# Carry sums: bias contribution moved from extra matmul rows to a small per-column vector computation, with channel renumbering and overlapped first projections

A Trainium2 kernel in raw Bass for eight cores, reviewed for correctness before it was run.

## The reference

~~~python
import numpy as np
import jax
import jax.numpy as jnp
def _softmax(x, axis=-1):
    return jax.nn.softmax(x, axis=axis)
def _gelu(x):
    return jax.nn.gelu(x, approximate=True)
def _silu(x):
    return jax.nn.silu(x)
def _sigmoid(x):
    return jax.nn.sigmoid(x)
def _layernorm(x, axis=-1, eps=1e-5):
    m = jnp.mean(x, axis=axis, keepdims=True)
    v = jnp.var(x, axis=axis, keepdims=True)
    return (x - m) / jnp.sqrt(v + eps)
def _scatter_add(tgt, idx, src, axis=0):
    return tgt.at[idx].add(src)
def _segment_sum(src, seg, n):
    return jax.ops.segment_sum(src, seg, n)
kernel_name = 'mk_prb_d1_jaxref_1024_67583b'
def setup_inputs(seed: int = 0):
    np.random.seed(seed)
    _w = jnp.asarray
    def _L0_attn_setup():
        import jax, jax.numpy as jnp
        import numpy as np
        B, S, D = (4, 4096, 1024)
        key = jax.random.key(seed)
        ks = jax.random.split(key, 7)
        scale = 1.0 / np.sqrt(D)
        return {'x': jax.random.normal(ks[0], (B, S, D), dtype=jnp.float32), 'Wk': jax.random.normal(ks[1], (D, D), dtype=jnp.float32) * scale, 'bk': jax.random.normal(ks[2], (D,), dtype=jnp.float32) * scale, 'Wv': jax.random.normal(ks[3], (D, D), dtype=jnp.float32) * scale, 'bv': jax.random.normal(ks[4], (D,), dtype=jnp.float32) * scale, 'Wq': jax.random.normal(ks[5], (D, D), dtype=jnp.float32) * scale, 'bq': jax.random.normal(ks[6], (D,), dtype=jnp.float32) * scale}
    _L0_attn_in = _L0_attn_setup()
    def _L0_ffn_setup():
        import jax, jax.numpy as jnp
        import numpy as np
        import math
        D_IN = 1024
        FEATURES = (4096, 4096, 1024)
        BATCH, SEQ = (8, 2048)
        def _conn_dense(kernel_bool, x):
            w = jnp.where(kernel_bool, jnp.float32(1.0), jnp.float32(-1.0))
            return x @ w
        key = jax.random.key(seed)
        kx, kk0, kk1, kk2 = jax.random.split(key, 4)
        x = jax.random.normal(kx, (BATCH, SEQ, D_IN), dtype=jnp.float32)
        k0 = jax.random.randint(kk0, (2 * D_IN, FEATURES[0]), 0, 2).astype(jnp.bool_)
        k1 = jax.random.randint(kk1, (FEATURES[0], FEATURES[1]), 0, 2).astype(jnp.bool_)
        k2 = jax.random.randint(kk2, (FEATURES[1], FEATURES[2]), 0, 2).astype(jnp.bool_)
        s0 = jnp.asarray(1.0 / math.sqrt(2 * D_IN), dtype=jnp.float32)
        s1 = jnp.asarray(1.0 / math.sqrt(FEATURES[0]), dtype=jnp.float32)
        s2 = jnp.asarray(1.0 / math.sqrt(FEATURES[1]), dtype=jnp.float32)
        return {'x': x, 'k0': k0, 'k1': k1, 'k2': k2, 's0': s0, 's1': s1, 's2': s2}
    _L0_ffn_in = _L0_ffn_setup()
    _d = {
        "L0_attn_x": _L0_attn_in["x"],
        "L0_attn_Wk": _L0_attn_in["Wk"],
        "L0_attn_bk": _L0_attn_in["bk"],
        "L0_attn_Wv": _L0_attn_in["Wv"],
        "L0_attn_bv": _L0_attn_in["bv"],
        "L0_attn_Wq": _L0_attn_in["Wq"],
        "L0_attn_bq": _L0_attn_in["bq"],
        "L0_ffn_k0": _L0_ffn_in["k0"],
        "L0_ffn_k1": _L0_ffn_in["k1"],
        "L0_ffn_k2": _L0_ffn_in["k2"],
        "L0_ffn_s0": _L0_ffn_in["s0"],
        "L0_ffn_s1": _L0_ffn_in["s1"],
        "L0_ffn_s2": _L0_ffn_in["s2"],
    }
    _x0 = _d["L0_attn_x"]
    _d["L0_attn_x"] = jax.random.normal(jax.random.fold_in(jax.random.key(seed), 1), (4, 8192, 1024), dtype=_x0.dtype)
    del _x0
    return _d
def reference(L0_attn_x, L0_attn_Wk, L0_attn_bk, L0_attn_Wv, L0_attn_bv, L0_attn_Wq, L0_attn_bq, L0_ffn_k0, L0_ffn_k1, L0_ffn_k2, L0_ffn_s0, L0_ffn_s1, L0_ffn_s2):
    def _L0_attn_ref(x, Wk, bk, Wv, bv, Wq, bq):
        import jax, jax.numpy as jnp
        import numpy as np
        B, S, D = (4, 4096, 1024)
        k = jnp.fft.fft(x @ Wk.T + bk)
        v = jnp.fft.fft(x @ Wv.T + bv)
        q = jnp.fft.fft(x @ Wq.T + bq)
        inv_q = jnp.conj(q)
        kv = jnp.cumsum(k * v, axis=1)
        queried = kv * inv_q
        nrm = jnp.sqrt(jnp.sum(jnp.abs(queried) ** 2, axis=-1, keepdims=True))
        queried = queried / (1e-09 + nrm)
        d = x.shape[-1]
        return jnp.real(jnp.fft.ifft(queried)) / np.sqrt(d).astype(np.float32)
    def _L0_ffn_ref(x, k0, k1, k2, s0, s1, s2):
        import jax, jax.numpy as jnp
        import numpy as np
        import math
        D_IN = 1024
        FEATURES = (4096, 4096, 1024)
        BATCH, SEQ = (8, 2048)
        def _conn_dense(kernel_bool, x):
            w = jnp.where(kernel_bool, jnp.float32(1.0), jnp.float32(-1.0))
            return x @ w
        h = jnp.concatenate([x, -x], axis=-1)
        h = s0 * _conn_dense(k0, h)
        h = jax.nn.relu(h) * 2
        h = s1 * _conn_dense(k1, h)
        h = jax.nn.relu(h) * 2
        h = s2 * _conn_dense(k2, h)
        return h
    x = L0_attn_x
    xn = _layernorm(x, axis=-1)
    x = x + _L0_attn_ref(xn, L0_attn_Wk, L0_attn_bk, L0_attn_Wv, L0_attn_bv, L0_attn_Wq, L0_attn_bq) + _L0_ffn_ref(xn, L0_ffn_k0, L0_ffn_k1, L0_ffn_k2, L0_ffn_s0, L0_ffn_s1, L0_ffn_s2)
    return x
~~~

## The kernel before

This version passed the check below.

Parts that the change does not touch are left out, as marked.

~~~python
import math
import numpy as np
import ml_dtypes
from contextlib import ExitStack
import concourse.bass as bass
import concourse.mybir as mybir
from concourse.bass_utils import run_bass_kernel_spmd
from concourse.alu_op_type import AluOpType as OP
F32 = mybir.dt.float32
BF16 = mybir.dt.bfloat16
U8 = mybir.dt.uint8
U16 = mybir.dt.uint16
F16 = mybir.dt.float16
F8 = mybir.dt.float8e4
AF = mybir.ActivationFunctionType
BF = ml_dtypes.bfloat16
D = 1024
NB = 512
NMB = 4
NDK = 8
TST = 512
NTC = 4
NST = 8
TC = NST * TST
# ... lines 25 to 28 left out
PROJ = ("kR", "kI", "vR", "vI", "qR", "qI")
N_LN = 2 * NST
def ln_own(t):
    return t + NST
X_WIDE = (NST + 1) * NTC
def x_slot(c):
    return c % 10 if c < X_WIDE else (c - X_WIDE) % 6
def x_before(c):
    same = [e for e in range(c) if x_slot(e) == x_slot(c)]
    return len(same), same[-1] if same else None
N_FOLD = 12
W_BUF = (0, 1, 2, 3, 4, 0, 1, 2, 3, 4, 2, 3)
def w_before(n):
    same = [m for m in range(n) if W_BUF[m] == W_BUF[n]]
    return len(same), same[-1] if same else None
CH_BCOL = 32
CH_BROW = 33
CH_SCOL = 53
CH_CARRY = 54
CH_OWN = 55
CH_END = CH_OWN + 24 * NST
def ch_fold(n):
    return 4 * n + (5 if n >= 8 else 0)
def ch_own(t, i):
    return CH_OWN + 24 * t + i
def cols(mb, ri):
    at = mb // 2 * 512 + ri * 256 + mb % 2 * 128
    return slice(at, at + 128)
GRAM_A = ((0, 0, 512, 0, 0), (0, 512, 1024, 0, 512),
          (1, 128, 640, 1, 0), (1, 640, 1024, 1, 512), (7, 896, 1024, 1, 896),
          (2, 256, 768, 3, 0), (2, 768, 1024, 3, 512), (6, 768, 1024, 3, 768))
GRAM_B = ((4, 512, 1024, 2, 0), (3, 384, 896, 2, 512))
GRAM_C = ((3, 896, 1024, 0, 0), (5, 640, 1024, 0, 128))
LOWER = (((7, 0, 0), (6, 1, 0), (2, 1, 768)), ((5, 0, 0), (3, 0, 640), (4, 1, 0), (1, 1, 512)))
GSCALE = 2.0 ** -8
ORDER = ("P1", "P2", "P6", "P5", "P7", "P4", "P3")
BANK = {"P1": 0, "P6": 0, "P7": 0, "P4": 0, "P2": 1, "P5": 2, "P3": 2}
OPENS = ("P1", "P2", "P5")
LAYERS = [(0, 0), (1, 0)]
# ... lines 68 to 70 left out
PAIRS = (4, 4, 1)
CHUNKS = (28, 56, 14)
# ... lines 73 to 79 left out
N_STEP, N_QUAD, N_CHUNK = _s, _q, _c
RING = 6
C1 = 2.0 ** -8
def step_of(layer, t, pair, prod, q):
    return STEP0[(layer, t)] + 14 * pair + 2 * ORDER.index(prod) + q
def layer_end(layer, t):
# ... lines 86 to 92 left out
PROD_AT = {"P1": 0, "P2": 1, "P4": 2, "P7": 3, "P5": 4, "P3": 5, "P6": 6}
# ... lines 94 to 101 left out
UNITS = ([(0, mh, m) for mh in range(4) for m in range(2)]
# ... lines 103 to 105 left out
N_TERN, FIRST_UNITS = 8, 6
# ... lines 107 to 112 left out
SUM_SPOTS = {p: _u + i for i, p in enumerate(_places[:-1])}
SPOTS = {p: _u + i for i, p in enumerate(_places[1:])}
assert _u + len(SPOTS) == len(UNITS)
TERN = (0, 0, 0, 1, 0, 1, 0, 1)
TERN_BEFORE = [max((x for x in range(u) if TERN[x] == TERN[u]), default=-1) for u in range(N_TERN)]
LATE = ((), (0,), (1,), (2, 3))
def host_consts():
    e = np.arange(512)[:, None].astype(np.float64)
    trig = np.zeros((2, 512, 512))
    G = np.zeros((NMB, 2, 128, 512))
# ... lines 123 to 136 left out
def build_nc():
    nc = bass.Bass("TRN2", target_bir_lowering=False)
    x_own = nc.dram_tensor("x_own", [TC, D], F32, kind="ExternalInput")
    x_extra = nc.dram_tensor("x_extra", [TC, D], F32, kind="ExternalInput")
    Wmat = nc.dram_tensor("Wmat", [N_FOLD, 128, NDK * 256], F32, kind="ExternalInput")
    bvec = nc.dram_tensor("bvec", [128, 3 * NDK], F32, kind="ExternalInput")
    kraw = nc.dram_tensor("kraw", [HALF0[-1], 128, 4 * 1024], U8, kind="ExternalInput")
    s0r = nc.dram_tensor("s0r", [128, 1], F32, kind="ExternalInput")
    s1r = nc.dram_tensor("s1r", [128, 1], F32, kind="ExternalInput")
    s2r = nc.dram_tensor("s2r", [128, 1], F32, kind="ExternalInput")
    maskr = nc.dram_tensor("maskr", [128, 1], F32, kind="ExternalInput")
    trigm = nc.dram_tensor("trigm", [D, 512], BF16, kind="ExternalInput")
    Gm = nc.dram_tensor("Gm", [D, 512], BF16, kind="ExternalInput")
    identm = nc.dram_tensor("identm", [128, 128], BF16, kind="ExternalInput")
    xn_dram = nc.dram_tensor("xn_dram", [TC, D], F16, kind="Internal")
    xnt_dram = nc.dram_tensor("xnt_dram", [NST, 128, NDK * TST], F16, kind="Internal")
    partial_dram = nc.dram_tensor("partial_dram", [TC, D], BF16, kind="Internal")
    w0c = nc.dram_tensor("w0c", [4, 7, 128, 2 * 4 * 256], F8, kind="Internal")
    w1c = nc.dram_tensor("w1c", [8, 7, 128, 16 * 256], F8, kind="Internal")
    w2c = nc.dram_tensor("w2c", [7, 2, 128, 8 * 512], F8, kind="Internal")
    out = nc.dram_tensor("out", [TC, D], F32, kind="ExternalOutput")
    es = ExitStack()
    def sem(name):
        return es.enter_context(nc.semaphore(name))
    def sb(name, shape, dt):
        return es.enter_context(nc.sbuf_tensor(name, shape, dt))
# ... lines 163 to 240 left out
    pd = [es.enter_context(nc.psum_tensor(f"pd{i}", [128, 1024], F32))
# ... lines 242 to 245 left out
    def layout(part, *specs):
        made, pos = {}, 0
        with ExitStack() as stack:
            for at, name, shape, dt, size in specs:
                if at * 1024 > pos:
                    stack.enter_context(nc.sbuf_tensor(f"gap_{part}_{at}", [128, at * 1024 - pos], U8))
                made[name] = stack.enter_context(nc.sbuf_tensor(name, shape, dt))
                pos = (at + size) * 1024
        return made
    la = layout("a",
                *[(4 * i, f"xring{i}", [128, D], F32, 4) for i in range(6)],
                *[(24 + 4 * i, f"wsd{i}", [128, 8 * 256], BF16, 4) for i in range(2)],
                *[(8 + 4 * i, f"xring{i}", [128, D], F32, 4) for i in range(6, 10)],
                (48, "trig", [128, 8 * 512], BF16, 8),
                (56, "xn_x", [128, 32 * D], F16, 64),
                *[(120 + 16 * i, "A" + p, [128, NDK * D], BF16, 16) for i, p in enumerate("kvq")],
                (168, "xn_f0", [128, NDK * TST], F16, 8),
                *[(176 + 8 * i, f"wtmp{i}", [128, 8 * 256], F32, 8) for i in range(2)])
    lb = layout("b",
                (32, "gram", [128, NDK * D], F16, 16),
                *[(48 + 4 * i, f"prod{i}", [128, 2 * D], BF16, 4) for i in range(2)],
                *[(56 + 2 * i, f"xav{i}", [128, D], BF16, 2) for i in range(2)],
                (80, "brow_k", [1, D], BF16, 2), (82, "brow_v", [1, D], BF16, 2),
                (84, "srow", [1, D], F16, 2), (86, "t16", [1, 512], BF16, 1),
                (192, "xn_t0", [128, NTC * D], F16, 8),
                (200, "xsum", [128, D], F32, 4), (204, "xsum_h", [128, D], F16, 2))
    lc = layout("c",
                (24, "z0", [128, NMB * D], BF16, 8),
                *[(32 + 2 * i, f"u{i}", [128, D], BF16, 2) for i in range(2)],
                *[(36 + 2 * i, f"y{i}", [128, D], BF16, 2) for i in range(2)],
                *[(40 + 2 * i, f"kv{i}", [128, D], BF16, 2) for i in range(2)],
                (44, "tern1", [128, 4 * 1024], U8, 4),
                (48, "z1", [128, NMB * D], BF16, 8),
                *[(56 + 6 * i, f"proj{i}", [128, 3 * D], BF16, 6) for i in range(NMB)],
                *[(80 + 2 * i, f"eo{i}", [128, D], BF16, 2) for i in range(4)],
                (88, "squares", [128, D], BF16, 2),
                (92, "sG", [128, 8 * 512], BF16, 8),
                (100, "xn_t", [128, NTC * D], F16, 8),
                *[(108 + 4 * i, f"w8s{i}", [128, 4 * 1024], F8, 4) for i in range(2)],
                (116, "tern0", [128, 4 * 1024], U8, 4),
                (176, "xn_f1", [128, NDK * TST], F16, 8),
                *[(184 + 4 * i, f"raw{i}", [128, 4 * 1024], U8, 4) for i in range(2)],
                *[(192 + 4 * i, f"sums{i}", [128, 4 * 1024], U8, 4) for i in range(2)],
                *[(200 + 3 * i, f"w8q{i}", [128, 3 * 1024], F8, 3) for i in range(2)])
    lw = layout("w", *[(8 * i, f"wtmp{i + 2}", [128, 8 * 256], F32, 8) for i in range(3)])
    ld = layout("d",
                *[(4 * i, f"ring{i}", [128, 4096], F8, 4) for i in range(RING)],
                *[(24 + q, f"b12_{q}", [128, 512], F16, 1) for q in range(2)],
                *[(26 + 2 * q, f"snap2_{q}", [128, 512], F32, 2) for q in range(2)],
                *[(32 + 8 * i, f"r1{p}", [128, 16 * 256], F16, 8) for i, p in enumerate(ORDER)],
                (88, "part3", [128, D], BF16, 2),
                (90, "xtP4", [128, 4 * 256], F16, 2),
                (100, "xn_b", [128, NDK * TST], F16, 8),
                *[(116 + 2 * i, f"xt{p}", [128, 4 * 256], F16, 2) for i, p in enumerate(("P6", "P7"))],
                *[(120 + 8 * i, f"r0{p}", [128, 16 * 256], F16, 8) for i, p in enumerate(ORDER)],
                *[(176 + 4 * i + 2 * q, f"snap{i}_{q}", [128, 512], F32, 2) for i in range(2) for q in range(2)],
                *[(184 + 4 * i, f"xa{i}", [128, D], F32, 4) for i in range(4)],
                *[(200 + 2 * i, f"part{i}", [128, D], BF16, 2) for i in range(3)])
    xring = [la[f"xring{i}"] for i in range(10)]
    wsd, wtmp, trig, xn_x = [la["wsd0"], la["wsd1"]], [la["wtmp0"], la["wtmp1"]], la["trig"], la["xn_x"]
    wtmp += [lw["wtmp2"], lw["wtmp3"], lw["wtmp4"]]
    sA = {p: la["A" + p] for p in "kvq"}
    xn_f = [la["xn_f0"], lc["xn_f1"]]
    raw_t = [lc["raw0"], lc["raw1"]]
    gram, prod, xav = lb["gram"], [lb["prod0"], lb["prod1"]], [lb["xav0"], lb["xav1"]]
    brow, srow, t16 = {"k": lb["brow_k"], "v": lb["brow_v"]}, lb["srow"], lb["t16"]
    z_t = [lc["z0"], lc["z1"]]
    u_t, y_t, kv_t = ([lc[f"{n}{i}"] for i in range(2)] for n in ("u", "y", "kv"))
    proj = [lc[f"proj{i}"] for i in range(NMB)]
    eo_t = [lc[f"eo{i}"] for i in range(4)]
    squares, sG, xn_t = lc["squares"], lc["sG"], lc["xn_t"]
    ring = [ld[f"ring{i}"] for i in range(RING)]
    b12 = [ld["b12_0"], ld["b12_1"]]
    snap = [[ld[f"snap{i}_{q}"] for q in range(2)] for i in range(3)]
    r0 = {p: ld["r0" + p] for p in ORDER}
# ... lines 321 to 324 left out
    w8q, w8s = [lc["w8q0"], lc["w8q1"]], [lc["w8s0"], lc["w8s1"]]
    xsum, xsum_h = lb["xsum"], lb["xsum_h"]
    def own_block(t):
        return xn_t if t else lb["xn_t0"]
    def layer_scale(layer):
        return (s_scales[:, 8:9], s_scales[:, 4:5], 1.0)[layer]
# ... lines 331 to 346 left out
    def _(sync):
# ... lines 348 to 352 left out
        def transpose_own(t):
            sync.wait_ge(s_xnw, 16 * (t + 1))
            if t >= 2:
                sync.wait_ge(s_mm, ch_own(t - 2, 23) + 1)
                sync.wait_ge(s_xts[t % 2], 16 * (t // 2))
            elif t == 1:
                sync.wait_ge(s_wsd, 7)
            for dk in range(NDK):
                sync.dma_start(
                    xn_f[t % 2][:, dk * TST:(dk + 1) * TST],
                    xn_dram.ap()[t * TST:(t + 1) * TST, dk * 128:(dk + 1) * 128],
                    transpose=True).then_inc(s_xnt[t % 2], 16)
        def store_transposed(t):
            sync.wait_ge(s_xnt[t % 2], 16 * 8 * (t // 2 + 1))
            sync.dma_start(xnt_dram.ap()[t], xn_f[t % 2][:]).then_inc(s_xts[t % 2], 16)
        def load_w(n):
# ... lines 369 to 373 left out
        for c in range(24):
            load_x(sync, c)
        sync.dma_start(trig[:], trigm.ap().rearrange("(k p) m -> p k m", p=128)).then_inc(s_const, 16)
        sync.dma_start(ident_t[:], identm.ap()).then_inc(s_const, 16)
        sync.dma_start(braw[:], bvec.ap()).then_inc(s_bias, 16)
# ... lines 379 to 430 left out
    def _(te):
        def free_bank(n):
            if n >= 4:
                te.wait_ge(s_ev, n - 3)
            return singles[n % 4]
        def gram_blocks(group, tb):
            xb = xn_x[:, tb * D:(tb + 1) * D]
            for g, (i, lo, hi, pair, at) in enumerate(group):
                mm = te.matmul(pd[pair][:, at:at + hi - lo], xb[:, i * 128:(i + 1) * 128], xb[:, lo:hi],
                               start=(tb == 0 and at % 512 == 0), stop=(tb == 31), skip_group_check=True)
                if tb == 31 and (g + 1 == len(group) or group[g + 1][3] != pair):
                    mm.then_inc(s_gram, 1)
        for tb in range(32):
            te.wait_ge(s_xn, tb + 1)
# ... lines 445 to 450 left out
        def fold(n):
            te.wait_ge(s_wsd, n + 1)
            ch = ch_fold(n)
            for dm in range(2):
                for eo in range(2):
                    bank = free_bank(ch)
                    for ek in range(4):
                        at = eo * 1024 + ek * 256 + dm * 128
                        mm = te.matmul(bank, wsd[n % 2][:, at:at + 128],
                                       trig[:, (eo * 4 + ek) * 512:(eo * 4 + ek + 1) * 512],
                                       start=(ek == 0), stop=(ek == 3))
                    mm.then_inc(s_mm, 1)
                    ch += 1
        bk = bsd[:].rearrange("p (e b k) -> p e b k", e=2, b=3)
        def bias_columns():
            te.wait_ge(s_bsd, 1)
            bank = free_bank(CH_BCOL)
            for mb in range(NMB):
                for ri in range(2):
                    for ek in range(4):
                        eo = mb // 2
                        cs = cols(mb, ri)
                        at = eo * 2048 + ek * 512 - eo * 512
                        c = 3 * (2 * mb + ri)
                        mm = te.matmul(bank[:, c:c + 3], trig[:, at + cs.start:at + cs.stop], bk[:, eo, :, ek],
                                       start=(mb + ri + ek == 0), stop=(ek == 3), skip_group_check=True)
            mm.then_inc(s_mm, 1)
        def bias_rows():
            for b in range(2):
                for eo in range(2):
                    n = CH_BROW + 2 * b + eo
                    bank = free_bank(n)
                    for ek in range(4):
                        at = eo * 2048 + ek * 512
                        mm = te.matmul(bank[0:1, :], bk[:, eo, b, ek:ek + 1], trig[:, at:at + 512],
                                       start=(ek == 0), stop=(ek == 3))
                    mm.then_inc(s_mm, 1)
        def token_sums():
            te.wait_ge(s_xsh, 1)
            te.wait_ge(s_gv, 2)
            for h in range(2):
                at = pd[0][0:1, 512:1024] if h == 0 else pd[1][0:1, 0:512]
                te.matmul(at, one_t[:, 0:1], xsum_h[:, h * 512:(h + 1) * 512],
                          start=True, stop=True).then_inc(s_gram, 1)
        def lower_rows(rnd):
            for x in range(2):
                for j, pair, at in LOWER[rnd]:
                    if pair == x:
                        for i in range(j):
                            mm = te.matmul(pd[pair][:, at + i * 128: at + (i + 1) * 128],
                                           gram[:, i * D + j * 128: i * D + (j + 1) * 128],
                                           ident_t[:], start=True, stop=True)
                mm.then_inc(s_low, 1)
        te.wait_ge(s_const, 16 * 2)
        te.wait_ge(s_ga, 4)
        te.wait_ge(s_gv, 3)
        for n in range(4):
            fold(n)
        token_sums()
        for n in range(4, 8):
            fold(n)
        bias_columns()
        bias_rows()
        te.wait_ge(s_gv, 5)
        te.wait_ge(s_srow, 2)
        lower_rows(0)
        fold(8)
        fold(9)
        te.wait_ge(s_la, 1)
        te.wait_ge(s_lv, 2)
        lower_rows(1)
        fold(10)
        fold(11)
        bank = free_bank(CH_SCOL)
        for j in range(NDK):
            mm = te.matmul(bank[:, j:j + 1], srow[0:1, j * 128:(j + 1) * 128], one_t[0:1, 0:1],
                           start=True, stop=True)
        mm.then_inc(s_mm, 1)
        def project(t, i):
            p, ri = PROJ[i % 6]
            cs = cols(i // 6, "RI".index(ri))
            bank = free_bank(ch_own(t, i))
            for dk in range(NDK):
                mm = te.matmul(bank, sA[p][:, dk * D + cs.start: dk * D + cs.stop],
                               xn_f[t % 2][:, dk * TST:(dk + 1) * TST], start=(dk == 0), stop=(dk == NDK - 1))
            mm.then_inc(s_mm, 1)
        def carry_sums():
            acc = free_bank(CH_CARRY)
            def reduce(i):
                te.wait_ge(s_prod, i + 1)
                rows = slice(0, 128 if i < NDK else 1)
                for mb in range(NMB):
                    for ri in range(2):
                        cs = cols(mb, ri)
                        te.matmul(acc[:, 4 * ri + mb:4 * ri + mb + 1], prod[i % 2][rows, cs], one_t[rows, 0:1],
                                  start=(i + mb + ri == 0), stop=(i == NDK), skip_group_check=True)
                        mm = te.matmul(acc[:, 8 + mb:9 + mb], prod[i % 2][rows, D + cs.start:D + cs.stop],
                                       one_t[rows, 0:1], start=False, stop=(i == NDK and ri == 1),
                                       skip_group_check=True)
                mm.then_inc(s_red if i < NDK else s_mm, 1)
            te.wait_ge(s_la, 3)
            te.wait_ge(s_lv, 4)
            for i in range(NDK + 1):
                if i >= 2:
                    te.wait_ge(s_xav, i - 1)
                rows = slice(0, 128 if i < NDK else 1)
                for eo in range(2):
                    o = pd[i % 2][rows, eo * 512:(eo + 1) * 512]
                    for j in range(NDK):
                        w = gram[:, j * D + i * 128: j * D + (i + 1) * 128] if i < NDK else scol[:, j:j + 1]
                        te.matmul(o, w, sA["v"][:, j * D + eo * 512: j * D + (eo + 1) * 512],
                                  start=(j == 0), stop=False)
                    w = srow[0:1, i * 128:(i + 1) * 128] if i < NDK else t16[0:1, 0:1]
                    mm = te.matmul(o, w, brow["v"][0:1, eo * 512:(eo + 1) * 512], start=False, stop=True)
                mm.then_inc(s_q, 1)
                if i >= 1:
                    reduce(i - 1)
            reduce(NDK)
        def inverse(t, tci):
            q = 4 * t + tci
            te.wait_ge(s_z, NMB * (t + 1))
            if t == NST - 1:
                pair = pd[3]
                te.wait_ge(s_sq, q)
            else:
                pair = pd[q % 2]
                if q >= 2:
                    te.wait_ge(s_sq, q - 1)
            for eo in range(2):
                for x in range(4):
                    mb, ri = 2 * eo + x // 2, x % 2
                    at = mb * D + ri * 512 + tci * 128
                    mm = te.matmul(pair[:, eo * 512:(eo + 1) * 512], z_t[t % 2][:, at:at + 128],
                                   sG[:, (2 * mb + ri) * 512:(2 * mb + ri + 1) * 512],
                                   start=(x == 0), stop=(x == 3))
            mm.then_inc(s_ifft, 1)
        carry_sums()
        te.wait_ge(s_sg, 16)
        for t in range(NST):
            te.wait_ge(s_xnt[t % 2], 16 * 8 * (t // 2 + 1))
            for i in range(24):
                project(t, i)
                if t >= 1 and i in (17, 21):
                    for tci in range(2):
                        inverse(t - 1, tci + (2 if i == 21 else 0))
        for layer, t in LAYERS:
            if layer == 0:
                te.wait_ge(s_xnc, t + 1)
            elif layer == 1:
                te.wait_ge(s_r0, 8 * (t + 1))
            else:
                te.wait_ge(s_r1, 8 * (t + 1))
            for pair in range(PAIRS[layer]):
                for ip, prod_ in enumerate(ORDER):
                    for q in range(2):
                        quad = QUAD0[(layer, t)] + 2 * pair + q
                        bank = banks[BANK[prod_]][q]
                        if quad < 2 and prod_ in ("P1", "P2"):
                            te.wait_ge(s_sq, 4 * (NST - 1))
                        elif quad < 2 and prod_ == "P5":
                            te.wait_ge(s_ev, CH_END)
                        elif prod_ == "P1":
                            na, nvv = c21_before(quad - 1)
# ... lines 614 to 640 left out
                        else:
# ... lines 642 to 645 left out
                            for mi in range(2):
                                for kt in range(nk):
# ... lines 648 to 656 left out
                                    mm = te.matmul(
# ... lines 658 to 660 left out
                                        skip_group_check=True)
                        mm.then_inc(s_step, 1)
                if (layer, t) == (0, 0):
                    for tci in LATE[pair]:
                        inverse(NST - 1, tci)
    @block.scalar
    def _(sc):
# ... lines 668 to 672 left out
        def normalize(L):
# ... lines 674 to 692 left out
            for j in range(NTC):
# ... lines 694 to 696 left out
                if c >= X_WIDE + 1 and c + 5 < NTC * N_LN:
                    load_x(sc, c + 5)
        def evict(n, dst, src, **kw):
            sc.wait_ge(s_mm, n + 1)
            sc.activation(dst, src, AF.Identity if kw else AF.Copy, **kw).then_inc(s_ev, 1)
        def convert(dst, src, scale, bias):
            at = 10 + (-4, -3, -1, 1).index(bias)
            return sc.activation(dst, src, AF.Identity, scale=scale, bias=s_scales[:, at:at + 1], saturate=False)
        def prepare_quarters(u):
# ... lines 706 to 710 left out
            convert(w8q[u % 2][:, 2048:3072], t[:, 2048:3072], -1.0, 1).then_inc(s_pa0, 1)
        def prepare(u):
            scale = 2.0 if UNITS[u][0] else 1.0
            sc.wait_ge(s_pd, u + 1)
# ... lines 715 to 718 left out
        def gram_rows(done, i, lo, hi, pair, at):
            sc.wait_ge(s_gram, done)
            sc.activation(gram[:, i * D + lo:i * D + hi], pd[pair][:, at:at + hi - lo], AF.Copy,
                          scale=GSCALE).then_inc(s_ga, 1)
        def lower_row(rnd, j, at):
            sc.wait_ge(s_low, 2 * rnd + 1)
            sc.copy(gram[:, j * D:j * D + j * 128], pd[0][:, at:at + j * 128]).then_inc(s_la, 1)
        def evict_fold(n):
            for i in range(4):
# ... lines 728 to 739 left out
        sc.wait_ge(s_xs, 32)
        sc.copy(xsum_h[:], xsum[:]).then_inc(s_xsh, 1)
        for n in range(4):
            evict_fold(n)
        for h, bank in enumerate((pd[0][0:1, 512:1024], pd[1][0:1, 0:512])):
            sc.wait_ge(s_gram, 6 + h)
            sc.activation(srow[0:1, h * 512:(h + 1) * 512], bank, AF.Copy, scale=GSCALE).then_inc(s_srow, 1)
        for n in range(4, 8):
            evict_fold(n)
        evict(CH_BCOL, bcol[:], singles[CH_BCOL % 4][:, 0:24])
        gram_done(sc)
        for b, p in enumerate("kv"):
            for eo in range(2):
                n = CH_BROW + 2 * b + eo
                evict(n, brow[p][0:1, eo * 512:(eo + 1) * 512], singles[n % 4][0:1, :])
        lower_row(0, 7, 0)
        evict_fold(8)
        evict_fold(9)
        lower_row(1, 5, 0)
        lower_row(1, 3, 640)
        evict_fold(10)
        prepare_quarters(0)
        evict_fold(11)
        evict(CH_SCOL, scol[:], singles[CH_SCOL % 4][:, 0:NDK])
        prepare(0)
        for i in range(NDK + 1):
            sc.wait_ge(s_q, i + 1)
            if i >= 2:
                sc.wait_ge(s_prod, i - 1)
            rows = slice(0, 128 if i < NDK else 1)
            sc.copy(xav[i % 2][rows, :], pd[i % 2][rows, :]).then_inc(s_xav, 1)
            if i in (1, 4):
                prepare_quarters(1 + i // 4)
            if i in (2, 5):
                prepare(1 + i // 4)
            if i == 7:
                normalize(ln_own(1))
        evict(CH_CARRY, red[:], singles[CH_CARRY % 4][:, 0:12])
        def evict_proj(t, i):
            mb, pr = i // 6, i % 6
            if t >= 1 and pr == 0:
                sc.wait_ge(s_z, NMB * (t - 1) + mb + 1)
            c = 3 * (2 * mb + pr % 2) + pr // 2
            n = ch_own(t, i)
            evict(n, proj[mb][:, pr * 512:(pr + 1) * 512], singles[n % 4], bias=bcol[:, c:c + 1], scale=1.0)
        def evict_inverse(t, tci):
            q = 4 * t + tci
            pair = pd[3] if t == NST - 1 else pd[q % 2]
            sc.wait_ge(s_ifft, q + 1)
            if q >= 4:
                sc.wait_ge(s_pw[q % 4], 16 * (q // 4))
            sc.copy(eo_t[q % 4][:], pair[:, :]).then_inc(s_eo, 1)
            if q >= 1:
                sc.wait_ge(s_sq, q)
            sc.activation(squares[:], pair[:, :], AF.Square, accum_out=S_t[:, q:q + 1]).then_inc(s_sq, 1)
        for i in range(24):
            evict_proj(0, i)
            if i in (1, 6, 13):
                prepare_quarters(3 + i // 6)
            if i in (3, 9, 16):
                prepare(3 + i // 8)
            if i == 22:
                normalize(ln_own(2))
        for t in range(1, NST):
            at = dict(zip((3, 9, 14, 17) if t == 1 else (3, 6, 14, 17, 20), OWN_UNITS[t]))
            for i in range(24):
                evict_proj(t, i)
                if t == 1 and i in (1, 6):
                    prepare_quarters(FIRST_UNITS + i // 6)
                if i == 22 and t + 2 < NST:
                    normalize(ln_own(t + 2))
                if i in (17, 21):
# ... lines 812 to 850 left out
    def _(v):
# ... lines 852 to 860 left out
        v.wait_ge(s_dve, nv)
        v.memset(red[:], 0.0).then_inc(s_init, 1)
        def statistics(L):
            b = L % 2
# ... lines 865 to 880 left out
        def halves(n):
            w, o = wtmp[W_BUF[n]], wsd[n % 2]
            v.wait_ge(s_w[W_BUF[n]], 16 * (w_before(n)[0] + 1))
            if n >= 2:
                v.wait_ge(s_mm, ch_fold(n - 2) + 4)
            own(v.tensor_add(o[:, 0:1024], w[:, 0:1024], w[:, 1024:2048]))
            v.wait_ge(s_dve, nv)
            v.tensor_sub(o[:, 1024:2048], w[:, 0:1024], w[:, 1024:2048]).then_inc(s_wsd, 1)
        def prepare(u):
            layer, h, i = UNITS[u][0], HALF0[u], u % 2
            if layer == 0:
# ... lines 892 to 897 left out
                v.scalar_tensor_tensor(src, raw_t[0][:].bitcast(U16), 257.0,
                                       raw_t[1][:].bitcast(U16), op0=OP.add, op1=OP.subtract).then_inc(s_tern, 1)
                v.wait_ge(s_tern, u + 1)
            else:
# ... lines 902 to 907 left out
                v.tensor_scalar(q[:, 1024:1536], src[:, 1024:1536], 128.0, float(0x3838),
                                op0=OP.mult, op1=OP.add).then_inc(s_pq, 1)
            f = 1.0 if layer else 2.0
            a11, a12, a22, a21 = (src[:, x * 512:(x + 1) * 512] for x in range(4))
# ... lines 912 to 920 left out
            v.wait_ge(s_dve, nv)
            v.scalar_tensor_tensor(o4, a12, f * 0x0303, o2, op0=OP.add, op1=OP.subtract).then_inc(s_pd, 1)
        def gram_rows(done, i, lo, hi, pair, at):
            v.wait_ge(s_gram, done)
            v.tensor_scalar(gram[:, i * D + lo:i * D + hi], pd[pair][:, at:at + hi - lo], GSCALE, None,
                            op0=OP.mult).then_inc(s_gv, 1)
        def lower_row(rnd, j, at):
            v.wait_ge(s_low, 2 * rnd + 2)
            v.tensor_copy(gram[:, j * D:j * D + j * 128], pd[1][:, at:at + j * 128]).then_inc(s_lv, 1)
        for L in range(NST):
            statistics(L)
# ... lines 932 to 961 left out
        v.wait_ge(s_dve, nv)
        v.tensor_sub(o3[:, 1], b3[:, :, 0:4], b3[:, :, 4:8]).then_inc(s_bsd, 1)
        for n in range(2, 10):
            halves(n)
        lower_row(0, 6, 0)
        lower_row(0, 2, 768)
        halves(10)
        halves(11)
        gram_done(v)
        own(v.memset(t16[:], TC * GSCALE))
        prepare(0)
        lower_row(1, 4, 0)
        lower_row(1, 1, 512)
        def products(i):
            rows = slice(0, 128 if i < NDK else 1)
            a = sA["k"][:, i * D:(i + 1) * D] if i < NDK else brow["k"][0:1, :]
            o = prod[i % 2]
            v.wait_ge(s_xav, i + 1)
            if i >= 2:
                v.wait_ge(s_red, i - 1)
            a4 = a.rearrange("p (e h c) -> p e h c", e=2, h=2)
            q4 = xav[i % 2][rows, :].rearrange("p (e h c) -> p e h c", e=2, h=2)
            o4 = o[rows, D:2 * D].rearrange("p (e h c) -> p e h c", e=2, h=2)
            own(v.tensor_mul(o[rows, 0:D], a, xav[i % 2][rows, :]))
            own(v.tensor_mul(o4[:, :, 0], a4[:, :, 1], q4[:, :, 0]))
            v.wait_ge(s_dve, nv)
            v.tensor_mul(o4[:, :, 1], a4[:, :, 0], q4[:, :, 1]).then_inc(s_prod, 1)
        for i in range(NDK + 1):
            products(i)
            if i in (0, 3):
                prepare(1 + i // 3)
            if i == 5:
                statistics(ln_own(1))
        v.wait_ge(s_ev, CH_CARRY + 1)
        own(v.tensor_copy(carry[:, 4:8], red[:, 4:8]))
        v.wait_ge(s_dve, nv)
        own(v.tensor_sub(red[:, 4:8], red[:, 0:4], red[:, 4:8]))
        own(v.tensor_copy(red[0:1, 8:9], carry[0:1, 4:5]))
        v.wait_ge(s_dve, nv)
        own(v.tensor_copy(red[0:1, 4:5], red[0:1, 0:1]))
        v.wait_ge(s_dve, nv)
        carry2 = carry[:].rearrange("p (m r) -> p r m", r=2)
        own(v.tensor_scalar(carry2[:, 0], red[:, 4:8], s_scales[:, 3:4], None, op0=OP.mult))
        own(v.tensor_scalar(carry2[:, 1], red[:, 8:12], s_scales[:, 3:4], None, op0=OP.mult))
        REAL, IMAG = slice(0, 512), slice(512, 1024)
        ROW0 = slice(0, 1)
        def elementwise(t, mb):
            k, kv, q = (proj[mb][:, i * D:(i + 1) * D] for i in range(3))
            x = mb % 2
            u, y, w = u_t[x], y_t[x], kv_t[x]
            z = z_t[t % 2][:, mb * D:(mb + 1) * D]
            v.wait_ge(s_ev, ch_own(t, 6 * mb + 5) + 1)
            v.wait_ge(s_dve, nv)
            own(v.tensor_mul(u[:], k, kv))
# ... lines 1016 to 1047 left out
            x4 = xn_b[:].rearrange("p (h k a c) -> p h a k c", h=2, k=4, a=2)
            o = {p: xt[p][:].rearrange("p (k c) -> p k c", k=4) for p in xt}
            own(v.tensor_sub(x4[:, 0, 1], x4[:, 0, 1], x4[:, 0, 0]))
            v.wait_ge(s_dve, nv)
            own(v.tensor_sub(o["P6"], x4[:, 1, 1], x4[:, 0, 1]))
            v.wait_ge(s_dve, nv)
            own(v.tensor_sub(o["P7"], o["P6"], x4[:, 0, 0]))
            v.wait_ge(s_dve, nv)
            v.tensor_sub(o["P4"], o["P6"], x4[:, 1, 0]).then_inc(s_xnc, 1)
        prepare(3)
        prepare(4)
        elementwise(0, 0)
        prepare(5)
        elementwise(0, 1)
        statistics(ln_own(2))
        elementwise(0, 2)
        for u in OWN_UNITS[1][:2]:
            prepare(u)
        elementwise(0, 3)
        for t in range(1, NST):
            units = list(OWN_UNITS[t])
            elementwise(t, 0)
            for u in units[2:4]:
                prepare(u)
            elementwise(t, 1)
            for u in units[4:]:
                prepare(u)
            if t + 2 < NST:
                statistics(ln_own(t + 2))
# ... lines 1077 to 1087 left out
        for layer, t in LAYERS:
# ... lines 1089 to 1112 left out
            for pair in range(PAIRS[layer]):
                quads = [QUAD0[(layer, t)] + 2 * pair + q for q in range(2)]
                if layer == 2:
                    cs = s_scales[:, 15:16]
                    v.wait_ge(s_dve, nv)
                    for name, si, bk, prod_, done, xi, part in (
# ... lines 1119 to 1128 left out
                        for q in range(2):
                            o = xa[xi + q][:, part]
                            v.wait_ge(s_step, step_of(layer, t, pair, prod_, q) + 1)
                            v.scalar_tensor_tensor(o, banks[bk][q], cs, o, op0=OP.mult,
                                                   op1=OP.add).then_inc(done, 1)
                    continue
                r = r0 if layer == 0 else r1
                at = [slice((2 * pair + q) * 512, (2 * pair + q + 1) * 512) for q in range(2)]
                b11, b21, b22 = ([r[p][:, at[q]] for q in range(2)] for p in ("P1", "P2", "P3"))
                for i, (si, bk, prod_, done, dst) in enumerate((
                        (0, 1, "P2", s_c11, b11), (2, 2, "P5", s_c22, b22),
                        (1, 2, "P3", s_c12, [b12[0][:], b12[1][:]]))):
                    for q in range(2):
                        v.wait_ge(s_step, step_of(layer, t, pair, prod_, q) + 1)
                        v.wait_ge(s_snap, 6 * (quads[q] // 2) + 2 * si + q + 1)
                        v.scalar_tensor_tensor(dst[q], banks[bk][q], scale, snap[si][q][:],
                                               op0=OP.mult, op1=OP.add).then_inc(done, 1)
                    for q in range(2):
                        v.wait_ge(done, quads[q] + 1)
# ... lines 1148 to 1167 left out
    def _(g):
        def sum_tokens(e):
            for tb in range(4 * e, 4 * e + 4):
# ... lines 1171 to 1174 left out
                else:
                    g.wait_ge(s_xs, tb)
                    g.tensor_tensor(xsum[:], xsum[:], xb, op=OP.add).then_inc(s_xs, 1)
        for e in range(NST):
            sum_tokens(e)
# ... lines 1180 to 1227 left out
        def load_tile(t):
            for i in range(4):
                rows = slice(t * TST + i * 128, t * TST + (i + 1) * 128)
                if t >= 1:
                    g.wait_ge(s_ow[i], 16 * t)
                g.dma_start(xa[i][:], x_own.ap()[rows, :]).then_inc(s_bx[i], 16)
                g.dma_start(part_b[i][:], partial_dram.ap()[rows, :]).then_inc(s_pr[i], 16)
        for layer, t in LAYERS:
            for pair in range(PAIRS[layer]):
# ... lines 1237 to 1248 left out
            if layer == 2:
                last = QUAD0[(2, t)] + 2
                for i in range(4):
# ... lines 1252 to 1255 left out
                    else:
                        g.wait_ge(s_c12, last)
                    g.dma_start(out.ap()[rows, :], xa[i][:]).then_inc(s_ow[i], 16)
                if t + 1 < NST:
                    load_tile(t + 1)
    es.close()
    return nc
def kernel(L0_attn_x, L0_attn_Wk, L0_attn_bk, L0_attn_Wv, L0_attn_bv,
# ... lines 1264 to 1266 left out
    B, S, _ = x.shape
# ... lines 1268 to 1308 left out
~~~

## The change

The carry, the sum over earlier tokens of k*v in the FFT domain, got its bias terms from a rank-one matmul in every Gram block and a ninth single-row trip, fed by bias rows laid along the free dimension. The change drops those rows. It multiplies the token-sum column by the k and v matrices into 16 PSUM columns, forms b_k·(s·A_v + T·b_v) + (s·A_k)·b_v on VectorE in fp32, and adds it to the reduced carry. Bank channels are renumbered, the first two own projections run on TensorE while VectorE finishes the last product, and `prepare(3)` moves ahead of the carry wait.

~~~diff
--- before.py
+++ after.py
@@ -41,17 +41,17 @@
 def w_before(n):
     same = [m for m in range(n) if W_BUF[m] == W_BUF[n]]
     return len(same), same[-1] if same else None
 CH_BCOL = 32
-CH_BROW = 33
-CH_SCOL = 53
-CH_CARRY = 54
-CH_OWN = 55
+CH_SCOL = 49
+CH_SVEC = 50
+CH_CARRY = 53
+CH_OWN = 52
 CH_END = CH_OWN + 24 * NST
 def ch_fold(n):
-    return 4 * n + (5 if n >= 8 else 0)
+    return 4 * n + (1 if n >= 8 else 0)
 def ch_own(t, i):
-    return CH_OWN + 24 * t + i
+    return CH_OWN + 24 * t + i - (1 if (t, i) in ((0, 0), (0, 1)) else 0)
 def cols(mb, ri):
     at = mb // 2 * 512 + ri * 256 + mb % 2 * 128
     return slice(at, at + 128)
 GRAM_A = ((0, 0, 512, 0, 0), (0, 512, 1024, 0, 512),
@@ -264,10 +264,10 @@
     lb = layout("b",
                 (32, "gram", [128, NDK * D], F16, 16),
                 *[(48 + 4 * i, f"prod{i}", [128, 2 * D], BF16, 4) for i in range(2)],
                 *[(56 + 2 * i, f"xav{i}", [128, D], BF16, 2) for i in range(2)],
-                (80, "brow_k", [1, D], BF16, 2), (82, "brow_v", [1, D], BF16, 2),
-                (84, "srow", [1, D], F16, 2), (86, "t16", [1, 512], BF16, 1),
+                (80, "svec", [128, 256], F32, 1), (81, "bias_t", [128, 256], F32, 1),
+                (82, "bias_c", [128, 256], F32, 1), (84, "srow", [1, D], F16, 2),
                 (192, "xn_t0", [128, NTC * D], F16, 8),
                 (200, "xsum", [128, D], F32, 4), (204, "xsum_h", [128, D], F16, 2))
     lc = layout("c",
                 (24, "z0", [128, NMB * D], BF16, 8),
@@ -307,9 +307,9 @@
     sA = {p: la["A" + p] for p in "kvq"}
     xn_f = [la["xn_f0"], lc["xn_f1"]]
     raw_t = [lc["raw0"], lc["raw1"]]
     gram, prod, xav = lb["gram"], [lb["prod0"], lb["prod1"]], [lb["xav0"], lb["xav1"]]
-    brow, srow, t16 = {"k": lb["brow_k"], "v": lb["brow_v"]}, lb["srow"], lb["t16"]
+    srow, svec, bias_t, bias_c = (lb[x] for x in ("srow", "svec", "bias_t", "bias_c"))
     z_t = [lc["z0"], lc["z1"]]
     u_t, y_t, kv_t = ([lc[f"{n}{i}"] for i in range(2)] for n in ("u", "y", "kv"))
     proj = [lc[f"proj{i}"] for i in range(NMB)]
     eo_t = [lc[f"eo{i}"] for i in range(4)]
@@ -474,18 +474,8 @@
                         c = 3 * (2 * mb + ri)
                         mm = te.matmul(bank[:, c:c + 3], trig[:, at + cs.start:at + cs.stop], bk[:, eo, :, ek],
                                        start=(mb + ri + ek == 0), stop=(ek == 3), skip_group_check=True)
             mm.then_inc(s_mm, 1)
-        def bias_rows():
-            for b in range(2):
-                for eo in range(2):
-                    n = CH_BROW + 2 * b + eo
-                    bank = free_bank(n)
-                    for ek in range(4):
-                        at = eo * 2048 + ek * 512
-                        mm = te.matmul(bank[0:1, :], bk[:, eo, b, ek:ek + 1], trig[:, at:at + 512],
-                                       start=(ek == 0), stop=(ek == 3))
-                    mm.then_inc(s_mm, 1)
         def token_sums():
             te.wait_ge(s_xsh, 1)
             te.wait_ge(s_gv, 2)
             for h in range(2):
@@ -509,9 +499,8 @@
         token_sums()
         for n in range(4, 8):
             fold(n)
         bias_columns()
-        bias_rows()
         te.wait_ge(s_gv, 5)
         te.wait_ge(s_srow, 2)
         lower_rows(0)
         fold(8)
@@ -534,39 +523,51 @@
                 mm = te.matmul(bank, sA[p][:, dk * D + cs.start: dk * D + cs.stop],
                                xn_f[t % 2][:, dk * TST:(dk + 1) * TST], start=(dk == 0), stop=(dk == NDK - 1))
             mm.then_inc(s_mm, 1)
         def carry_sums():
-            acc = free_bank(CH_CARRY)
             def reduce(i):
                 te.wait_ge(s_prod, i + 1)
-                rows = slice(0, 128 if i < NDK else 1)
+                acc = free_bank(CH_CARRY)
                 for mb in range(NMB):
                     for ri in range(2):
                         cs = cols(mb, ri)
-                        te.matmul(acc[:, 4 * ri + mb:4 * ri + mb + 1], prod[i % 2][rows, cs], one_t[rows, 0:1],
-                                  start=(i + mb + ri == 0), stop=(i == NDK), skip_group_check=True)
-                        mm = te.matmul(acc[:, 8 + mb:9 + mb], prod[i % 2][rows, D + cs.start:D + cs.stop],
-                                       one_t[rows, 0:1], start=False, stop=(i == NDK and ri == 1),
+                        te.matmul(acc[:, 4 * ri + mb:4 * ri + mb + 1], prod[i % 2][:, cs], one_t[:, 0:1],
+                                  start=(i + mb + ri == 0), stop=(i == NDK - 1), skip_group_check=True)
+                        mm = te.matmul(acc[:, 8 + mb:9 + mb], prod[i % 2][:, D + cs.start:D + cs.stop],
+                                       one_t[:, 0:1], start=False, stop=(i == NDK - 1 and ri == 1),
                                        skip_group_check=True)
-                mm.then_inc(s_red if i < NDK else s_mm, 1)
+                mm.then_inc(s_red if i < NDK - 1 else s_mm, 1)
             te.wait_ge(s_la, 3)
             te.wait_ge(s_lv, 4)
-            for i in range(NDK + 1):
+            for i in range(NDK):
                 if i >= 2:
                     te.wait_ge(s_xav, i - 1)
-                rows = slice(0, 128 if i < NDK else 1)
                 for eo in range(2):
-                    o = pd[i % 2][rows, eo * 512:(eo + 1) * 512]
+                    o = pd[i % 2][:, eo * 512:(eo + 1) * 512]
                     for j in range(NDK):
-                        w = gram[:, j * D + i * 128: j * D + (i + 1) * 128] if i < NDK else scol[:, j:j + 1]
-                        te.matmul(o, w, sA["v"][:, j * D + eo * 512: j * D + (eo + 1) * 512],
-                                  start=(j == 0), stop=False)
-                    w = srow[0:1, i * 128:(i + 1) * 128] if i < NDK else t16[0:1, 0:1]
-                    mm = te.matmul(o, w, brow["v"][0:1, eo * 512:(eo + 1) * 512], start=False, stop=True)
+                        mm = te.matmul(o, gram[:, j * D + i * 128: j * D + (i + 1) * 128],
+                                       sA["v"][:, j * D + eo * 512: j * D + (eo + 1) * 512],
+                                       start=(j == 0), stop=(j == NDK - 1))
                 mm.then_inc(s_q, 1)
                 if i >= 1:
                     reduce(i - 1)
-            reduce(NDK)
+                if i == 1:
+                    bank = free_bank(CH_SVEC)
+                    te.wait_ge(s_ev, CH_SCOL + 1)
+                    for b in range(2):
+                        for mb in range(NMB):
+                            for ri in range(2):
+                                cs, c = cols(mb, ri), 8 * b + 4 * ri + mb
+                                for j in range(NDK):
+                                    mm = te.matmul(bank[:, c:c + 1],
+                                                   sA["kv"[b]][:, j * D + cs.start: j * D + cs.stop],
+                                                   scol[:, j:j + 1], start=(b + mb + ri + j == 0),
+                                                   stop=(j == NDK - 1), skip_group_check=True)
+                    mm.then_inc(s_mm, 1)
+            te.wait_ge(s_xnt[0], 16 * 8)
+            for i in range(2):
+                project(0, i)
+            reduce(NDK - 1)
         def inverse(t, tci):
             q = 4 * t + tci
             te.wait_ge(s_z, NMB * (t + 1))
             if t == NST - 1:
@@ -587,9 +588,9 @@
         carry_sums()
         te.wait_ge(s_sg, 16)
         for t in range(NST):
             te.wait_ge(s_xnt[t % 2], 16 * 8 * (t // 2 + 1))
-            for i in range(24):
+            for i in range(0 if t else 2, 24):
                 project(t, i)
                 if t >= 1 and i in (17, 21):
                     for tci in range(2):
                         inverse(t - 1, tci + (2 if i == 21 else 0))
@@ -747,12 +748,8 @@
         for n in range(4, 8):
             evict_fold(n)
         evict(CH_BCOL, bcol[:], singles[CH_BCOL % 4][:, 0:24])
         gram_done(sc)
-        for b, p in enumerate("kv"):
-            for eo in range(2):
-                n = CH_BROW + 2 * b + eo
-                evict(n, brow[p][0:1, eo * 512:(eo + 1) * 512], singles[n % 4][0:1, :])
         lower_row(0, 7, 0)
         evict_fold(8)
         evict_fold(9)
         lower_row(1, 5, 0)
@@ -761,21 +758,21 @@
         prepare_quarters(0)
         evict_fold(11)
         evict(CH_SCOL, scol[:], singles[CH_SCOL % 4][:, 0:NDK])
         prepare(0)
-        for i in range(NDK + 1):
+        for i in range(NDK):
+            if i == 2:
+                evict(CH_SVEC, svec[:, 0:16], singles[CH_SVEC % 4][:, 0:16])
             sc.wait_ge(s_q, i + 1)
             if i >= 2:
                 sc.wait_ge(s_prod, i - 1)
-            rows = slice(0, 128 if i < NDK else 1)
-            sc.copy(xav[i % 2][rows, :], pd[i % 2][rows, :]).then_inc(s_xav, 1)
+            sc.copy(xav[i % 2][:], pd[i % 2][:, :]).then_inc(s_xav, 1)
             if i in (1, 4):
                 prepare_quarters(1 + i // 4)
             if i in (2, 5):
                 prepare(1 + i // 4)
-            if i == 7:
+            if i == 6:
                 normalize(ln_own(1))
-        evict(CH_CARRY, red[:], singles[CH_CARRY % 4][:, 0:12])
         def evict_proj(t, i):
             mb, pr = i // 6, i % 6
             if t >= 1 and pr == 0:
                 sc.wait_ge(s_z, NMB * (t - 1) + mb + 1)
@@ -791,11 +788,15 @@
             sc.copy(eo_t[q % 4][:], pair[:, :]).then_inc(s_eo, 1)
             if q >= 1:
                 sc.wait_ge(s_sq, q)
             sc.activation(squares[:], pair[:, :], AF.Square, accum_out=S_t[:, q:q + 1]).then_inc(s_sq, 1)
-        for i in range(24):
+        sc.wait_ge(s_prod, NDK - 1)
+        for i in range(2):
             evict_proj(0, i)
-            if i in (1, 6, 13):
+        evict(CH_CARRY, red[:], singles[CH_CARRY % 4][:, 0:12])
+        for i in range(2, 24):
+            evict_proj(0, i)
+            if i in (2, 6, 13):
                 prepare_quarters(3 + i // 6)
             if i in (3, 9, 16):
                 prepare(3 + i // 8)
             if i == 22:
@@ -967,33 +968,56 @@
         lower_row(0, 2, 768)
         halves(10)
         halves(11)
         gram_done(v)
-        own(v.memset(t16[:], TC * GSCALE))
         prepare(0)
         lower_row(1, 4, 0)
         lower_row(1, 1, 512)
         def products(i):
-            rows = slice(0, 128 if i < NDK else 1)
-            a = sA["k"][:, i * D:(i + 1) * D] if i < NDK else brow["k"][0:1, :]
+            a = sA["k"][:, i * D:(i + 1) * D]
             o = prod[i % 2]
             v.wait_ge(s_xav, i + 1)
             if i >= 2:
                 v.wait_ge(s_red, i - 1)
             a4 = a.rearrange("p (e h c) -> p e h c", e=2, h=2)
-            q4 = xav[i % 2][rows, :].rearrange("p (e h c) -> p e h c", e=2, h=2)
-            o4 = o[rows, D:2 * D].rearrange("p (e h c) -> p e h c", e=2, h=2)
-            own(v.tensor_mul(o[rows, 0:D], a, xav[i % 2][rows, :]))
+            q4 = xav[i % 2][:].rearrange("p (e h c) -> p e h c", e=2, h=2)
+            o4 = o[:, D:2 * D].rearrange("p (e h c) -> p e h c", e=2, h=2)
+            own(v.tensor_mul(o[:, 0:D], a, xav[i % 2][:]))
             own(v.tensor_mul(o4[:, :, 0], a4[:, :, 1], q4[:, :, 0]))
             v.wait_ge(s_dve, nv)
             v.tensor_mul(o4[:, :, 1], a4[:, :, 0], q4[:, :, 1]).then_inc(s_prod, 1)
-        for i in range(NDK + 1):
+        def bias_part():
+            v.wait_ge(s_ev, CH_SVEC + 1)
+            bc = bcol[:].rearrange("p (m r b) -> p b r m", m=NMB, r=2)
+            sk, sv = (svec[:, 8 * b:8 * b + 8].rearrange("p (r m) -> p r m", r=2) for b in range(2))
+            tv, x, y = (bias_t[:, 8 * i:8 * i + 8].rearrange("p (r m) -> p r m", r=2) for i in range(3))
+            own(v.scalar_tensor_tensor(tv, bc[:, 1], TC * GSCALE, sv, op0=OP.mult, op1=OP.add))
+            own(v.tensor_mul(y, sk, bc[:, 1]))
+            v.wait_ge(s_dve, nv)
+            own(v.tensor_mul(x, bc[:, 0], tv))
+            v.wait_ge(s_dve, nv)
+            own(v.tensor_add(bias_c[:, 0:8], bias_t[:, 8:16], bias_t[:, 16:24]))
+            v.wait_ge(s_dve, nv)
+            for r in range(2):
+                own(v.tensor_mul(x[:, r], bc[:, 0, 1 - r], tv[:, r]))
+                own(v.tensor_mul(y[:, r], sk[:, 1 - r], bc[:, 1, r]))
+            v.wait_ge(s_dve, nv)
+            own(v.tensor_add(x, x, y))
+            v.wait_ge(s_dve, nv)
+            own(v.tensor_add(bias_c[:, 8:12], x[:, 0], x[:, 1]))
+        for i in range(NDK):
             products(i)
             if i in (0, 3):
                 prepare(1 + i // 3)
+            if i == 2:
+                bias_part()
             if i == 5:
                 statistics(ln_own(1))
+        prepare(3)
         v.wait_ge(s_ev, CH_CARRY + 1)
+        v.wait_ge(s_dve, nv)
+        own(v.tensor_add(red[:], red[:], bias_c[:, 0:12]))
+        v.wait_ge(s_dve, nv)
         own(v.tensor_copy(carry[:, 4:8], red[:, 4:8]))
         v.wait_ge(s_dve, nv)
         own(v.tensor_sub(red[:, 4:8], red[:, 0:4], red[:, 4:8]))
         own(v.tensor_copy(red[0:1, 8:9], carry[0:1, 4:5]))
@@ -1053,9 +1077,8 @@
             v.wait_ge(s_dve, nv)
             own(v.tensor_sub(o["P7"], o["P6"], x4[:, 0, 0]))
             v.wait_ge(s_dve, nv)
             v.tensor_sub(o["P4"], o["P6"], x4[:, 1, 0]).then_inc(s_xnc, 1)
-        prepare(3)
         prepare(4)
         elementwise(0, 0)
         prepare(5)
         elementwise(0, 1)
~~~

## The check

The check is the build for the chip, then a run in the instruction-level simulator with its race detector on. The run must end, and the outputs must be finite and agree with the reference within bounds. The ways it can end:

A. it passes
B. a data race: two accesses to the same memory (SBUF, PSUM or DRAM) that nothing orders, a PSUM bank conflict among them
C. a semaphore race: a wait that different increments can meet, or an increment or clear that is not ordered with a wait and can change what the wait sees
D. deadlock or hang: instructions wait on each other for ever, whether the build finds the cycle, the simulator stops, or the run times out
E. NaN or inf turns up in an output or on the way
F. wrong values: finite, but they differ from the reference by more than the check allows
G. a read of memory that was never written or still holds another tile's data, or an access out of bounds
H. the build refuses the kernel: no space, an operand or instruction that the hardware rules do not allow, or a check of the builder such as low-precision accumulation
I. the chip stops the program with an error

## The review, before the run

**Channel numbering.** Folds 0–7 take 0–31 and BCOL 32. Folds 8–11 take 33–48 through `4 * n + 1`. SCOL is 49, SVEC 50, projections (0,0) and (0,1) are 51 and 52, CARRY is 53, and (0,2) starts at 54. The last is 243, so `CH_END` = 244.
- TensorE raises `s_mm` in exactly this order: SVEC inside trip 1, both projections, then `reduce(NDK - 1)`.
- ScalarE evicts in the same order: SVEC before its trip 2, two `evict_proj`, CARRY, then `range(2, 24)`.

**Banks.** CARRY uses singles[1] from `reduce(0)` on, and `free_bank(53)` waits `s_ev >= 50`, so SCOL has left that bank. SVEC uses bank 2 and the projections use banks 3 and 0. The next user of bank 1 is channel 57, which waits `s_ev >= 54`, after the CARRY eviction. Only the first matmul of each interleaved group has `start`, and its columns are disjoint.

**Lost early wait.** `acc = free_bank(CH_CARRY)` no longer precedes trip 0. What remains is SCOL's `s_ev >= 46`, which covers folds 0–10 and one channel of fold 11. The old wait also left half of fold 11 open, so `sA["v"]` cannot lie there. SVEC, which reads `sA["k"]` and `scol`, waits `s_ev >= CH_SCOL + 1`.

**proj0 over xav0.** This is the least trustworthy place. `proj0` starts at 56 KiB and `xav0` occupies 56–58 KiB.
- The two early evictions write `proj[0][:, 0:1024]`, exactly 56–58 KiB. The last reader of `xav0` is `products(6)`, and `sc.wait_ge(s_prod, NDK - 1)` waits for 7, which covers it.
- `products(7)` reads `xav1` at 58–60 KiB. That region is first overwritten by (0,2), after the CARRY eviction, which implies `s_prod` = 8.

**tern1 over gram.** Unit 3 writes `tern1` at 44–48 KiB, which is Gram rows 6 and 7. `prepare(3)` now precedes the carry wait, but it follows `products(7)`. That waits `s_xav` = 8, then `s_q` = 8, so every Gram matmul has finished.

**New buffers at 80–83 KiB.** They lie over old `xn_x` blocks and under the later `eo_t`. The old readers are closed by `gram_done` and by ScalarE's wait on `s_xs` 32. `eo_t` is written only after `s_z`, which follows the carry on VectorE. Each [128,256] F32 tile is exactly 1 KiB, so the layout offsets hold.

**Counts.**
- `s_q`, `s_xav` and `s_prod` each reach 8 and `s_red` reaches 7.
- The largest waits shown are 8 on `s_q`, 8 on `s_xav`, 8 on `s_prod` (`reduce(7)`) and 6 on `s_red`.
- `halves(10)` waits `ch_fold(8) + 4` = 37, which is right.

**Deadlock.**
- ScalarE's SVEC eviction needs `reduce(0)`, hence `products(0)`, hence only xav copy 0.
- `bias_part` needs SVEC evicted, which precedes the xav copy that `products(2)` has already waited for.
- `normalize(ln_own(1))` at trip 6 needs the statistics VectorE makes at trip 5.
- The new `s_xnt[0]` wait needs only the transposes of tile 0. `transpose_own(0)` shows no carry wait, though the surrounding sync code is left out.
- ScalarE's CARRY eviction does not depend on `prepare(3)`.

**Arithmetic.** `svec` column 8b+4r+m holds s·A. `bcol` is 3(2m+r)+b, which `"p (m r b) -> p b r m"` matches. `bias_c[:, 0:8]` holds the RR and II sums. `[:, 8:12]` adds kI·vR and kR·vI, as `prod`'s second half does. T is `TC * GSCALE` = 16, the same scale as `srow`. The DC/Nyquist fix runs after the addition, so row 0 gets the right RR and II. All 12 columns are written before the read.

**VectorE ordering.** Every read-after-write and the reuse of `x` and `y` have a `v.wait_ge(s_dve, nv)` between them.

**Dtypes.** bf16 stationary against the `scol` column mixes types as the old code did, and the new sums stay in fp32 tiles.

The remaining doubt is a stale reference or wait in the code not shown.

Chances: A 88%, B 4%, C 1%, D 3%, E 0.5%, F 2%, G 0.5%, H 1%, I 0%.

Forecast: A

## The result

The version passed the check. It also gave the right result on a Trainium2 chip.

## An earlier try

An earlier version of this change failed with a data race:

~~~text
RaceCondition: Single-core race (core 0)
WRITE(xn_t0) without proper synchronization with prior op WRITE(wtmp1) that updates s_w1 to 32, but this WRITE only waited on s_w1 >= 16. The prior op is SDMA packets on HWDGE queue of SP (qSPDynamicHW) engines 0,1,2,3,4,5,6,7,8,9,10,11,12,13,14,15 (#47 on engine 0).
Prior Instruction I-122 :  SP DMACopy out=[dt.float32@wtmp1_set:[[2048, 128], [1, 2048]]] in=[dt.float32@Wmat_set+1572864:[[2048, 128], [1, 2048]]] queue=qSPDynamicHW mode=Copy oob_is_err=True cce_op=AluOpType.bypass single_packet=False ant_dge_precooked=True  update:S[s_w1]+=16
Current Instruction I-27211 : ACT Activation out=[dt.float16@xn_t0_set:[[4096, 128], [1, 1024]]] in=[dt.float32@xring2_set:[[1024, 128], [1, 1024]], dt.float32@shift0_set:[[4, 128], [1, 1]], dt.float32@rstd0_set:[[4, 128], [1, 1]], 0] func=ActivationFunctionType.Identity  update:S[s_xn]++1
~~~

From that version to this one:

~~~diff
--- before.py
+++ after.py
@@ -259,20 +259,20 @@
                 (48, "trig", [128, 8 * 512], BF16, 8),
                 (56, "xn_x", [128, 32 * D], F16, 64),
                 *[(120 + 16 * i, "A" + p, [128, NDK * D], BF16, 16) for i, p in enumerate("kvq")],
                 (168, "xn_f0", [128, NDK * TST], F16, 8),
                 *[(176 + 8 * i, f"wtmp{i}", [128, 8 * 256], F32, 8) for i in range(2)])
     lb = layout("b",
                 (32, "gram", [128, NDK * D], F16, 16),
                 *[(48 + 4 * i, f"prod{i}", [128, 2 * D], BF16, 4) for i in range(2)],
                 *[(56 + 2 * i, f"xav{i}", [128, D], BF16, 2) for i in range(2)],
-                (80, "svec", [128, 16], F32, 1), (81, "bias_t", [128, 24], F32, 1),
-                (82, "bias_c", [128, 12], F32, 1), (84, "srow", [1, D], F16, 2),
+                (80, "svec", [128, 256], F32, 1), (81, "bias_t", [128, 256], F32, 1),
+                (82, "bias_c", [128, 256], F32, 1), (84, "srow", [1, D], F16, 2),
                 (192, "xn_t0", [128, NTC * D], F16, 8),
                 (200, "xsum", [128, D], F32, 4), (204, "xsum_h", [128, D], F16, 2))
     lc = layout("c",
                 (24, "z0", [128, NMB * D], BF16, 8),
                 *[(32 + 2 * i, f"u{i}", [128, D], BF16, 2) for i in range(2)],
                 *[(36 + 2 * i, f"y{i}", [128, D], BF16, 2) for i in range(2)],
                 *[(40 + 2 * i, f"kv{i}", [128, D], BF16, 2) for i in range(2)],
                 (44, "tern1", [128, 4 * 1024], U8, 4),
                 (48, "z1", [128, NMB * D], BF16, 8),
@@ -755,19 +755,19 @@
         lower_row(1, 5, 0)
         lower_row(1, 3, 640)
         evict_fold(10)
         prepare_quarters(0)
         evict_fold(11)
         evict(CH_SCOL, scol[:], singles[CH_SCOL % 4][:, 0:NDK])
         prepare(0)
         for i in range(NDK):
             if i == 2:
-                evict(CH_SVEC, svec[:], singles[CH_SVEC % 4][:, 0:16])
+                evict(CH_SVEC, svec[:, 0:16], singles[CH_SVEC % 4][:, 0:16])
             sc.wait_ge(s_q, i + 1)
             if i >= 2:
                 sc.wait_ge(s_prod, i - 1)
             sc.copy(xav[i % 2][:], pd[i % 2][:, :]).then_inc(s_xav, 1)
             if i in (1, 4):
                 prepare_quarters(1 + i // 4)
             if i in (2, 5):
                 prepare(1 + i // 4)
             if i == 6:
@@ -1009,19 +1009,19 @@
             if i in (0, 3):
                 prepare(1 + i // 3)
             if i == 2:
                 bias_part()
             if i == 5:
                 statistics(ln_own(1))
         prepare(3)
         v.wait_ge(s_ev, CH_CARRY + 1)
         v.wait_ge(s_dve, nv)
-        own(v.tensor_add(red[:], red[:], bias_c[:]))
+        own(v.tensor_add(red[:], red[:], bias_c[:, 0:12]))
         v.wait_ge(s_dve, nv)
         own(v.tensor_copy(carry[:, 4:8], red[:, 4:8]))
         v.wait_ge(s_dve, nv)
         own(v.tensor_sub(red[:, 4:8], red[:, 0:4], red[:, 4:8]))
         own(v.tensor_copy(red[0:1, 8:9], carry[0:1, 4:5]))
         v.wait_ge(s_dve, nv)
         own(v.tensor_copy(red[0:1, 4:5], red[0:1, 0:1]))
         v.wait_ge(s_dve, nv)
         carry2 = carry[:].rearrange("p (m r) -> p r m", r=2)
~~~

## Why

**Layout offsets.** An earlier try decides this one. `layout` places a tile through the size written in KiB, `pos = (at + size) * 1024`, while the allocator uses the shape. It adds a gap only `if at * 1024 > pos`.

In that try `svec`, `bias_t` and `bias_c` had 16, 24 and 12 F32 columns, which is 64 + 96 + 48 = 208 bytes, yet each was declared as 1 KiB. Everything later in list `lb` then moved down, by 3072 - 208 = 2864 bytes if the allocator adds no padding (its padding is not shown).

`xn_t0`, meant to start at 192 KiB, began inside `wtmp1`, which ends there. The race report names that pair. The prior DMA reads `Wmat_set+1572864`, which is 6 × 128 × 2048, so it is the load for fold 6. A correctly placed `xn_t0` shares no bytes with `wtmp1` and needs no such ordering.

The version under review declares [128, 256] F32, exactly 1 KiB, and slices `svec[:, 0:16]` and `bias_c[:, 0:12]`. Apart from these shapes and slices nothing changed between the two versions.

**`proj0` over the `xav` tiles.** The two early evictions write 56–58 KiB, which is `xav0`. `sc.wait_ge(s_prod, NDK - 1)` waits for 7, so `products(6)`, the last reader of `xav0`, is done. Its earlier multiplies count too, because `v.wait_ge(s_dve, nv)` precedes the one that raises `s_prod`. `xav1` is first overwritten by projection (0,2), after the CARRY eviction, hence after `s_prod` = 8. TensorE's `reduce(6)` also waits for `s_prod` 7 ahead of the two projections, so the evictions' waits on `s_mm` carry the same order.

**`tern1` over `gram`.** Unit 3 is the first that `TERN` sends to `tern1`. `prepare(3)` follows `products(7)`, which waits for `s_xav` 8, which follows `s_q` 8. Placed before `products(7)`, it could overwrite Gram rows 6 and 7 while the last Gram matmuls read them, unless a wait in the left-out lines of `prepare` stops it (not run).

**Channel order.** SVEC, two projections and CARRY are 50, 51, 52 and 53, in banks 2, 3, 0 and 1. TensorE and ScalarE use the same order. `s_ev` counts evictions and does not name them. Had CARRY been evicted first, the 52nd eviction would be CARRY's, and channel 55, which waits for `s_ev` 52, could overwrite bank 3 before channel 51 was read (not run).

**PSUM flags.** In the CARRY bank, groups stay open across eight trips. Only `start=(i + mb + ri == 0)` clears the bits. The Trainium skill's page "PSUM — Partial Sum Buffer" says that a clearing matmul clears the whole bank's bits in the quadrants it writes. A start on each column at trip 0 would therefore make earlier columns overwrite at trip 1 (not run).

**Numbers.** The bias part is b_k·(s·A_v + T·b_v) + (s·A_k)·b_v. `TC * GSCALE` is 16, the token count T scaled by `GSCALE` as `srow` is. The addition comes before the row-0 correction, so that correction sees complete sums.

**Not settled.** The passing runs cover the left-out lines as a whole. They do not show which wait protects each access there, nor how much slack each ordering has.

## On a chip

This version also gave the right result on a Trainium2 chip, so for that run nothing the simulator passed went wrong. The Trainium skill's page "PSUM — Partial Sum Buffer" says that accumulate bits persist between kernels and that bank collisions can return wrong data. The matmuls whose flags are shown answer the first with a `start` on the first matmul into each new group's bank; that the bank orderings hold under other timings rests on the semaphore waits, some of them left out, not on further chip runs.

## The review in hindsight

The forecast was right. The step that mattered most is the sentence "Each [128,256] F32 tile is exactly 1 KiB, so the layout offsets hold": the earlier try failed on exactly that point, with smaller shapes declared at the same size. The review gave it one sentence and named `proj0` over `xav0` as the place to trust least. That overlap was closed correctly by the wait for `s_prod` 7.

One argument is looser than it looks. The review says the old wait left half of fold 11 open, "so `sA["v"]` cannot lie there". The old wait, `s_ev` 51, left channels 51 and 52 open, the last two of fold 11. The new bound, `s_ev` 46, leaves three of its four channels open. The old pass does not by itself cover the additional one; it would if all four channels of a fold go to the same matrix, but that code is left out. The passing run agrees with the conclusion.

## What to carry to other kernels

When a layout helper takes both a shape and a declared size, compute the bytes of every new tile and compare the two. Where gaps are computed from the declared sizes, as here, a tile smaller than declared moves every later tile in the list, and the report may name two buffers the change never mentioned. When the order of PSUM results changes, list producer and evictor order side by side with bank numbers, because a counting semaphore does not say which result was evicted.
